# A change to a kernel

A Trainium2 kernel in raw Bass. Each change is traced through the code before it is run; then its result is given, and at the end why.

## The inputs

From the reference program:

~~~python
kernel_name = 'mk_lm_tower_d1_tok_ids1024_r4_bd6b4f'
~~~

The reference program's inputs, by name, type and shape:

~~~text
x: int32 [64, 128]
L0_tok_tw0: float32 [64, 256]
L0_tok_tw1: float32 [448, 256]
L0_tok_tw2: float32 [3584, 256]
L0_tok_tw3: float32 [46161, 256]
L0_tok_ts0: float32 [1, 256]
L0_tok_ts1: float32 [1, 256]
L0_tok_ts2: float32 [1, 256]
L0_tok_ts3: float32 [1, 256]
L0_attn_norm1_w: float32 [256]
L0_attn_in_proj_w: float32 [1064, 256]
L0_attn_conv_w: float32 [544, 1, 4]
L0_attn_conv_b: float32 [544]
L0_attn_A_param: float32 [8, 16]
L0_attn_dt_bias: float32 [8]
L0_attn_D_skip: float32 [8]
L0_attn_out_proj_w: float32 [256, 512]
L0_attn_out_proj_b: float32 [256]
L0_attn_norm2_w: float32 [256]
L0_attn_fc1_w: float32 [1024, 256]
L0_attn_fc1_b: float32 [1024]
L0_attn_fc2_w: float32 [256, 1024]
L0_attn_fc2_b: float32 [256]
L0_ffn_weight_int8: int8 [256, 256]
L0_ffn_weight_scale: float32 [256, 1]
L0_ffn_bias: float32 [256]
~~~

## The kernel

This version passes the check below. Parts that the changes do not touch are left out, as marked.

~~~python
from contextlib import ExitStack
import concourse.bass as bass
from concourse import mybir
from concourse.alu_op_type import AluOpType as ALU
ACT = mybir.ActivationFunctionType
AX = mybir.AxisListType
F32 = mybir.dt.float32
BF16 = mybir.dt.bfloat16
I32 = mybir.dt.int32
I8 = mybir.dt.int8
P = 128
SEQS, LEN, D = 64, 128, 256
KD = D // P
G = 4
GROUPS = SEQS // G
TOK = G * LEN
# ... lines 17 to 21 left out
TAPS = 4
# ... lines 23 to 39 left out
MAGIC = 12582912.0
# ... lines 41 to 48 left out
        self.sem, self.per = sem, per
    def at(self, g, k=None):
        return g * self.per + (self.per if k is None else k)
def build(nc, a, out):
    with ExitStack() as ctx:
        def sb(name, shape, dt=F32):
            return ctx.enter_context(nc.sbuf_tensor(name, shape, dt))
        def sem(name):
            return ctx.enter_context(nc.semaphore(name))
        def signal(name, per):
            return Signal(sem(name), per)
# ... lines 60 to 64 left out
        w_q = sb("w_q", [P, KD, D], BF16)
        ident = sb("ident", [P, P])
        ident_b = sb("ident_b", [P, P], BF16)
# ... lines 68 to 78 left out
        mu3 = sb("mu3", [P, SEQS])
# ... lines 80 to 87 left out
        def cn(name, rows=slice(0, P)):
            s, n = where[name]
            return cols[rows, s:s + n]
        bank = [ctx.enter_context(nc.psum_tensor(f"bank{i}", [P, 512], F32)) for i in range(8)]
# ... lines 92 to 112 left out
        def dve_scale_pair(dve, n):
            dve.wait_ge(gathered[2 * n // GATHERS], 16 * GATHERS)
            dve.wait_ge(ts_row, n + 1)
            dve.tensor_tensor(h[:, 2 * n * D:(2 * n + 2) * D], pair_bank[n % len(pair_bank)][:, :],
                              h[:, 2 * n * D:(2 * n + 2) * D], ALU.mult).then_inc(ts_used, 1)
        LATE_WEIGHTS = ((w_fc1, "w_fc1"), (w_out, "w_out"), (w_fc2, "w_fc2"), (fc2_b, "fc2_b"), (out_b, "out_b"))
        def rows(g, j=0, n=1):
            return h[:, bass.ds((g * G + j) * D, n * D)]
        with ExitStack() as part:
            def tmp(name, shape, dt=F32):
                return part.enter_context(nc.sbuf_tensor(name, shape, dt))
# ... lines 124 to 159 left out
            def _(sp):
                sp.dma_start(ids[:], a["ids_t"]).then_inc(ids_in, 16)
                sp.dma_start(ts4[:], a["ts"]).then_inc(const_in, 16)
                sp.dma_start(tsb[:], a["ts_rows"]).then_inc(const_in, 16)
                sp.dma_start(cols[:], a["cols"]).then_inc(const_in, 16)
                sp.dma_start(ident[:], a["ident"]).then_inc(const_in, 16)
                for n, (src, np_, nr, _) in enumerate(tiles):
                    if n >= RING:
                        sp.wait_ge(tile_read, n - RING + 1)
                    sp.dma_start(ring[n % RING][0:np_, 0:nr, :], src).then_inc(rows_in[n % RING], 16)
                for dst, name in LATE:
                    sp.dma_start(dst[:], a[name]).then_inc(w_late, 16)
            @block.gpsimd
            def _(pool):
# ... lines 174 to 182 left out
            def _(act):
# ... lines 184 to 194 left out
                for q in range(QUADS):
# ... lines 196 to 199 left out
                    act.activation(hot4[:, q % 2, :], bank[2 + q % 2][0:4, :], ACT.Copy).then_inc(hot_rows, 1)
# ... lines 201 to 209 left out
            def _(pe):
# ... lines 211 to 234 left out
                pe.transpose(bank[2][0:4, 0:P], tmax[:], ident[:]).then_inc(maxT, 1)
                pe.wait_ge(max_step, 3)
                pe.wait_ge(ones_made, 1)
                pe.matmul(bank[3][:, 0:4], ones[0:4, :], diag[:], start=True, stop=True).then_inc(maxT, 1)
            @block.vector
            def _(dve):
# ... lines 241 to 250 left out
                dve.tensor_scalar(hot[:, :, 0], ge[:, 1, :], -1.0, 1.0, ALU.mult, ALU.add).then_inc(hot_made, 1)
                for i in (1, 2):
                    dve.tensor_tensor(hot[:, :, i], ge[:, i, :], ge[:, i + 1, :], ALU.subtract).then_inc(hot_made, 1)
                dve.tensor_copy(hot[:, :, 3], ge[:, 3, :]).then_inc(hot_made, 1)
                dve.tensor_scalar(tok[:, 2, :], ge[:, 1, :], MAGIC, None, ALU.mult).then_inc(hot_made, 1)
# ... lines 256 to 260 left out
                dve.tensor_tensor(small[:, 2:4], small[:, 2:4], small[:, 0:2], ALU.add).then_inc(newton, 1)
# ... lines 262 to 272 left out
                def fold_rows(np_, tier, t, r0, nr):
                    acc = peak[0:np_, tier - 1, 0:nr, :]
# ... lines 275 to 312 left out
                dve.tensor_reduce(tmaxr[:, 0:1], bank[2][0:4, 0:P], AX.X, ALU.max).then_inc(max_step, 1)
                dve.wait_ge(max_step, 2)
                dve.tensor_scalar(diag[:], ident[0:4, 0:4], tmaxr[:, 0:1], None, ALU.mult).then_inc(max_step, 1)
                n = 4
                dve.wait_ge(maxT, 2)
                dve.tensor_scalar(small[:, 4:8], bank[3][:, 0:4], 1e-8, None, ALU.max).then_inc(tok_step, 1)
# ... lines 319 to 333 left out
        def sb(name, shape, dt=F32):
            return stage.enter_context(nc.sbuf_tensor(name, shape, dt))
# ... lines 336 to 368 left out
        half = sb("half", [P, G])
# ... lines 370 to 453 left out
        def dve_split_bias(dve):
            whole, rest, b3 = out_b, utok[:, 1, 0:D], bias3
# ... lines 456 to 460 left out
            dve.tensor_copy(b3[:], whole[:]).then_inc(halved, 1)
            dve.wait_ge(halved, 1)
            dve.tensor_tensor(rest[64:P], whole[64:P], b3[64:P], ALU.subtract).then_inc(halved, 1)
# ... lines 464 to 466 left out
            dve.tensor_tensor(rest[96:P], rest[96:P], b3[96:P], ALU.subtract).then_inc(halved, 1)
            dve.wait_ge(halved, 4)
            dve.tensor_copy(b3[96:P], rest[96:P]).then_inc(halved, 1)
        def pe_out_bias(pe, dst):
            pe.matmul(dst[:, :].rearrange("p (j c) -> p j c", j=2), pick[:],
                      bias3[:].unsqueeze(1).to_broadcast([P, 2, D]), start=True, stop=False,
                      skip_group_check=True)
        def dve_quantise(dve, g):
            tk = lambda i, j: tok[:, i, bass.ds(g * G + j, 1)]
            for j in range(G):
                dve.tensor_scalar(rows(g, j), rows(g, j), tk(0, j), tk(2, j), ALU.mult, ALU.add).then_inc(quant.sem, 1)
# ... lines 478 to 481 left out
        def dve_row_stats(dve, g):
# ... lines 483 to 491 left out
            dve.tensor_scalar(lnst[:, 0, :], mv[:, :, 1], 1e-5, None, ALU.add).then_inc(bn.sem, 1)
            dve.tensor_scalar(lnst[:, 3, :], mv[:, :, 1], 1.0 + 1e-6, 1e-11, ALU.mult, ALU.add).then_inc(bn.sem, 1)
            dve.tensor_scalar(lnst[:, 1, :], mv[:, :, 0], -1.0, None, ALU.mult).then_inc(bn.sem, 1)
        def pool_norm_factors(pool, g):
# ... lines 496 to 498 left out
            pool.tensor_tensor(lnst[:, 2, :], lnst[:, 0, :], half[:, 0:G], ALU.pow).then_inc(ln.sem, 1)
            pool.tensor_tensor(lnst[:, 6, :], lnst[:, 3, :], half[:, 0:G], ALU.pow).then_inc(ln.sem, 1)
            pool.wait_ge(ln.sem, ln.at(g, 2))
            pool.tensor_tensor(lnst[:, 7, :], lnst[:, 6, :], lnst[:, 1, :], ALU.mult).then_inc(ln.sem, 1)
            pool.tensor_copy(rs1[:, bass.ds(g * G, G)], lnst[:, 2, :]).then_inc(ln.sem, 1)
            pool.tensor_tensor(off1[:, bass.ds(g * G, G)], lnst[:, 1, :], lnst[:, 2, :], ALU.mult).then_inc(ln.sem, 1)
        def act_norm_rows(act, g):
# ... lines 506 to 510 left out
            for j in range(G):
                act.activation(xr[:, j, :], rows(g, j), ACT.Identity, bias=lnst[:, 7, j:j + 1],
                               scale=lnst[:, 6, j:j + 1]).then_inc(xr_ready.sem, 1)
# ... lines 514 to 524 left out
        def act_rows_T(act, g):
            for k in range(KD):
# ... lines 527 to 531 left out
                act.activation(xT[:, k, :], tb[k][:, :], ACT.Copy).then_inc(xT_ready.sem, 1)
# ... lines 533 to 547 left out
        def act_small_in(act, g):
# ... lines 549 to 554 left out
            act.activation(dt[:], dt_raw, ACT.Identity, bias=c("dt_bias")).then_inc(dt_in.sem, 1)
            act.activation(soft[:], dt_raw, ACT.Abs, bias=c("dt_bias")).then_inc(dt_in.sem, 1)
        def act_small_dt(act, g):
            act.preload_act_table_set("natural_log_exp_and_others")
            act.wait_ge(dt_in.sem, dt_in.at(g))
            act.activation(soft[:], soft[:], ACT.Exp, scale=-1.0).then_inc(dt_act.sem, 1)
            act.wait_ge(dt_act.sem, dt_act.at(g, 1))
            act.activation(soft[:], soft[:], ACT.Ln, bias=1.0).then_inc(dt_act.sem, 1)
# ... lines 563 to 567 left out
        def act_small_norm(act, g):
            act.wait_ge(ss_mm.sem, ss_mm.at(g))
            act.activation(bsq[:], tb[1][:, LEN:2 * LEN], ACT.Identity, bias=c("eps6")).then_inc(nrm_act.sem, 1)
        def act_small_rsqrt(act, g):
# ... lines 572 to 574 left out
            act.activation(nrm[:], nrm[:], ACT.Exp, scale=-0.5).then_inc(nrm_act.sem, 1)
        def dve_conv_small(dve, g):
            dve.wait_ge(tap0.sem, tap0.at(g))
            for i in range(1, TAPS):
                if i > 1:
                    dve.wait_ge(cv.sem, cv.at(g, i - 1))
                dve.scalar_tensor_tensor(bc[:, i:], tb[0][:, 0:LEN - i], c("bc_tap", TAPS - 1 - i), bc[:, i:],
                                         ALU.mult, ALU.add).then_inc(cv.sem, 1)
        def pe_ss(pe, g):
            pe.wait_ge(bc_sq.sem, bc_sq.at(g))
            pe.matmul(tb[1][:, LEN:2 * LEN], norm_sum[:], bsq[:], start=True, stop=True).then_inc(ss_mm.sem, 1)
# ... lines 586 to 591 left out
        def dve_bc(dve, g):
# ... lines 593 to 599 left out
            dve.scalar_tensor_tensor(nrm[:], bcd[:], 1.5, nrm[:], ALU.add, ALU.mult).then_inc(nrm_dve.sem, 1)
            dve.wait_ge(nrm_dve.sem, nrm_dve.at(g, 3))
            dve.tensor_tensor(bcd[:], bc[:], nrm[:], ALU.mult).then_inc(bc_ready.sem, 1)
        def sp_replicate(sp, g):
            sp.wait_ge(d_ready.sem, d_ready.at(g))
            if since(g):
                sp.wait_ge(d_in.sem, d_in.at(g - 1))
                sp.wait_ge(x_ready.sem, x_ready.at(g - 1))
            for j in range(G):
                sp.dma_start(d_rows[:, j, :], dd[SMALL * j:SMALL * j + HEADS, :]).then_inc(d_stored.sem, 16)
            sp.wait_ge(d_stored.sem, d_stored.at(g))
# ... lines 611 to 616 left out
            sp.wait_ge(bc_ready.sem, bc_ready.at(g))
            if since(g):
                sp.wait_ge(b_in.sem, b_in.at(g - 1))
                sp.wait_ge(c_in.sem, c_in.at(g - 1))
            for j in range(G):
                sp.dma_start(bc_rows[:, j, :], bcd[SMALL * j:SMALL * (j + 1), :]).then_inc(bc_stored.sem, 16)
            sp.wait_ge(bc_stored.sem, bc_stored.at(g))
            if since(g):
                sp.wait_ge(bk_ready.sem, bk_ready.at(g - 1))
                sp.wait_ge(kq.sem, kq.at(g - 1))
# ... lines 627 to 630 left out
        def act_rep(act, g, hgs):
# ... lines 632 to 636 left out
            for hg in hgs:
                for part, w in ((0, "omega"), (1, "neg_omega")):
                    act.activation(X2[:, :, part, hg * SC:(hg + 1) * SC], chunks(d_rep[:, hg, :]), ACT.Copy,
                                   scale=c(w, hg)).then_inc(x_ready.sem, 1)
# ... lines 641 to 649 left out
        def pool_recurrence(pool, g, steps):
# ... lines 651 to 656 left out
            for t in steps:
# ... lines 658 to 661 left out
                pool.tensor_tensor(Gs[:, t + 1, :, :], Gs[:, t, :, :], stp[:], ALU.add).then_inc(rec.sem, 1)
        def dve_last_steps(dve, g):
            for t in range(POOL_STEPS, CL):
# ... lines 665 to 667 left out
                dve.tensor_tensor(Gs[:, t + 1, :, :], Gs[:, t, :, :], stp[:], ALU.add).then_inc(rec.sem, 1)
        def dve_first_products(dve):
# ... lines 670 to 676 left out
            def spare(i, n):
                return qf[:, i * 512:i * 512 + n * 2 * LANES].rearrange("p (n a l) -> p n a l", a=2, l=LANES)
# ... lines 679 to 681 left out
            dve.tensor_tensor(im[2], X2[:, 0::2, :, :], X2[:, 1::2, :, :], ALU.add).then_inc(pair, 1)
            dve.wait_ge(pair, 1)
            dve.tensor_scalar(re[2], re[2], 1.0, None, ALU.add).then_inc(pair, 1)
            done = 3
            for k in (2, 4):
# ... lines 687 to 695 left out
                dve.tensor_tensor(im[2 * k], im[2 * k], spare(1, n), ALU.add).then_inc(pair, 1)
                dve.wait_ge(pair, done + 4)
                dve.tensor_tensor(re[2 * k], re[2 * k], cross, ALU.subtract).then_inc(pair, 1)
                done += 6
            for t in range(0, CL, 8):
# ... lines 701 to 707 left out
                dve.tensor_tensor(Gs[:, t + 8:t + 9, :, :], spare(0, 1), spare(1, 1), ALU.add).then_inc(pair, 1)
                done += 3
            for k in (4, 2):
# ... lines 711 to 717 left out
                dve.tensor_tensor(Gs[:, k:CL:2 * k, :, :], spare(0, n), spare(1, n), ALU.add).then_inc(pair, 1)
                done += 3
            dve.wait_ge(pair, done)
            dve.tensor_tensor(spare(0, CL // 2), X2[:, 0::2, :, :], Gs[:, 0:CL:2, ::-1, :], ALU.mult).then_inc(pair, 1)
# ... lines 722 to 734 left out
        def dve_keys(dve, g):
# ... lines 736 to 747 left out
            dve.tensor_tensor(rm_end[:], ends[:, 0, :], ends[:, 1, :], ALU.add).then_inc(kq.sem, 1)
# ... lines 749 to 758 left out
            dve.scalar_tensor_tensor(ends[:, 3, :], ends[:, 0, :], c("neg_part0"), ends[:, 3, :],
                                     ALU.mult, ALU.add).then_inc(kq.sem, 1)
# ... lines 761 to 771 left out
            dve.tensor_tensor(t1[:, 0], t1[:, 0], t1[:, 1], ALU.add).then_inc(kq.sem, 1)
# ... lines 773 to 777 left out
            dve.tensor_tensor(rm[:], sq4[:, :, 0, :], sq4[:, :, 1, :], ALU.add).then_inc(kq.sem, 1)
# ... lines 779 to 793 left out
        def act_u_tap0(act, g, tiles=range(UT)):
            for f in tiles:
# ... lines 796 to 798 left out
                act.activation(uT[:, f, :], pj[f][:, :], ACT.Identity, bias=c("u_bias", f),
                               scale=c("u_tap", f * TAPS + TAPS - 1)).then_inc(u_tap0.sem, 1)
        def dve_conv_u(dve, g, tiles):
            n = tiles[0] * (TAPS - 1)
            for i in range(1, TAPS):
                for f in tiles:
                    ps = pj[f][:, :].rearrange("p (s t) -> p s t", s=G)
                    acc = uT[:, f, :].rearrange("p (s t) -> p s t", s=G)
# ... lines 807 to 810 left out
                    dve.scalar_tensor_tensor(acc[:, :, i:], ps[:, :, 0:LEN - i],
                                             c("u_tap", f * TAPS + TAPS - 1 - i), acc[:, :, i:],
                                             ALU.mult, ALU.add).then_inc(u_cv.sem, 1)
# ... lines 814 to 848 left out
        def act_utok(act, g):
# ... lines 850 to 852 left out
            for j in range(G):
                act.wait_ge(u_T.sem, u_T.at(g, j + 1))
                act.activation(utok[:, j, :], tb[j % 2][:, :], ACT.Copy).then_inc(utok_ready.sem, 1)
        def act_layer_norm(act, g):
# ... lines 857 to 860 left out
            for j in range(G):
                act.activation(xl[:, j, :], rows(g, j), ACT.Identity, bias=off1[:, bass.ds(g * G + j, 1)],
                               scale=rs1[:, bass.ds(g * G + j, 1)]).then_inc(xl_ready.sem, 1)
        def dve_out_bias(dve, g):
            dve.wait_ge(xl_ready.sem, xl_ready.at(g))
            dve.tensor_tensor(xl[:], xl[:], out_b[:].unsqueeze(1).to_broadcast([P, G, D]), ALU.add) \
                .then_inc(xl_biased.sem, 1)
        def dve_fc2_bias(dve, g):
            dve.wait_ge(xl_ready.sem, xl_ready.at(g))
            dve.tensor_tensor(rows(g, 0, G).rearrange("p (j c) -> p j c", j=G),
                              rows(g, 0, G).rearrange("p (j c) -> p j c", j=G),
                              fc2_b[:].unsqueeze(1).to_broadcast([P, G, D]), ALU.add).then_inc(biased.sem, 1)
        score_bank = (tb[0], tb[1], pj[2], pj[3])
        def pe_scores(pe, g, hg):
# ... lines 875 to 883 left out
            for j in range(G):
                for ch in range(CH):
                    for hh in range(4):
                        own = slice(32 * hh, 32 * hh + 32)
                        t = j * LEN + ch * CL
# ... lines 889 to 891 left out
        def dve_mask(dve, g, hg, hh):
# ... lines 893 to 898 left out
            dve.tensor_tensor(MT[hh][:], score_bank[hh][:, :].rearrange("p (j t) -> p j t", j=G),
                              causal[:].rearrange("p c t -> p (c t)").unsqueeze(1).to_broadcast([P, G, LEN]),
                              ALU.mult).then_inc(m_ready.sem, 1)
        def pe_scan_out(pe, g, hg, pair):
            pe.wait_ge(m_ready.sem, m_ready.at(g, 4 * hg + (4 if hg and pair else 2 * pair + 2 + hg)))
            for j in range(G):
                for hh in (2 * pair, 2 * pair + 1):
                    head = 4 * hg + hh
                    last = pe.matmul(pj[head // 2][64 * (head % 2):64 * (head % 2) + 64, j * LEN:(j + 1) * LEN],
                                     utok[:, j, head * HP:(head + 1) * HP], MT[hh][:, j, :], start=True, stop=True)
            last.then_inc(y_mm.sem, 1)
        def dve_skip(dve, g, tiles):
            for f in tiles:
                dve.wait_ge(y_mm.sem, y_mm.at(g, f + 1))
                dve.scalar_tensor_tensor(uT[:, f, :], uT[:, f, :], c("d_skip", f), pj[f][:, :], ALU.mult, ALU.add) \
# ... lines 914 to 919 left out
        def pe_out(pe, g, bank, add_bias):
            pe.wait_ge(m_ready.sem, m_ready.at(g))
            if since(g) and bank is sbk:
# ... lines 923 to 925 left out
            for n in range(2):
                if add_bias:
                    pe_out_bias(pe, bank[n])
                for j in (2 * n, 2 * n + 1):
                    for f in range(UT):
                        if j == 0:
                            pe.wait_ge(yg_ready.sem, yg_ready.at(g, f + 1))
                        last = pe.matmul(bank[n][:, (j % 2) * D:(j % 2 + 1) * D], sz[:, f, j * LEN:(j + 1) * LEN],
                                         w_out[:, f, :], start=(f == 0 and not add_bias), stop=(f == UT - 1),
                                         skip_group_check=True)
                last.then_inc(o_mm.sem, 1)
        def dve_x2(dve, g, n, bank, biased_here):
# ... lines 938 to 942 left out
            dve.tensor_tensor(xl[:, 2 * n:2 * n + 2, :], bank[n][:, :].rearrange("p (j c) -> p j c", j=2),
                              xl[:, 2 * n:2 * n + 2, :], ALU.add).then_inc(x2_ready.sem, 1)
        def act_sum_squares(act, g, n):
# ... lines 946 to 948 left out
            for j in (2 * n, 2 * n + 1):
                act.activation(gl[n][:, (j % 2) * D:(j % 2 + 1) * D], xl[:, j, :], ACT.Square, scale=D ** -0.5,
                               accum_out=ssq[:, 0, j:j + 1]).then_inc(ssq_ready.sem, 1)
        def pool_rms(pool, g):
            pool.wait_ge(ssq_ready.sem, ssq_ready.at(g))
            pool.tensor_tensor(ssq[:, 1, :], ssq[:, 0, :], eps6[:], ALU.add).then_inc(rsq.sem, 1)
            pool.wait_ge(rsq.sem, rsq.at(g, 1))
            pool.tensor_tensor(ssq[:, 2, :], ssq[:, 1, :], half[:], ALU.pow).then_inc(rsq.sem, 1)
        def act_rms_rows(act, g, staged):
# ... lines 958 to 961 left out
            for j in range(G):
                act.activation(xr[:, j, :], xl[:, j, :], ACT.Copy, scale=ssq[:, 2, j:j + 1]).then_inc(xm_ready.sem, 1)
        def pe_mlp_T(pe, g):
            pe.wait_ge(xm_ready.sem, xm_ready.at(g))
            for k in range(KD):
                for j in range(G):
                    last = pe.matmul(sbk[k][:, j * LEN:(j + 1) * LEN], xr[:, j, k * P:(k + 1) * P], ident[:],
                                     start=(j == 0), stop=(j == G - 1), is_transpose=True, skip_group_check=True)
                last.then_inc(xm_T.sem, 1)
        def act_mlp_T(act, g):
            for k in range(KD):
                act.wait_ge(xm_T.sem, xm_T.at(g, k + 1))
                act.activation(mT[:, k, :], sbk[k][:, :], ACT.Copy).then_inc(xmT_ready.sem, 1)
        def act_seed(act, g):
            act.wait_ge(xmT_ready.sem, xmT_ready.at(g))
            act.wait_ge(x2_ready.sem, x2_ready.at(g))
            for n in range(2):
                act.activation(sbk[n][:, :].rearrange("p (j c) -> p j c", j=2), xl[:, 2 * n:2 * n + 2, :], ACT.Copy) \
                    .then_inc(seeded.sem, 1)
        def pe_fc1(pe, g, n, scanned):
# ... lines 982 to 988 left out
            for k in range(KD):
                last = pe.matmul(pj[n % 4][:, :], w_fc1[:, k, n * P:(n + 1) * P], mT[:, k, :],
                                 start=(k == 0), stop=(k == KD - 1))
            last.then_inc(f1_mm.sem, 1)
        def act_gelu(act, g, n):
# ... lines 994 to 998 left out
            act.activation(gl[n % LEAD][:], pj[n % 4][:, :], ACT.Gelu_apprx_tanh, bias=c("fc1_bias", n)) \
                .then_inc(gelu.sem, 1)
        def pe_fc2(pe, g, n):
# ... lines 1002 to 1004 left out
            for j in range(G):
                last = pe.matmul(sbk[j // 2][:, (j % 2) * D:(j % 2 + 1) * D], gl[n % LEAD][:, j * LEN:(j + 1) * LEN],
                                 w_fc2[:, n, :], start=False, stop=(n == FT - 1),
                                 skip_group_check=True)
# ... lines 1009 to 1011 left out
        def dve_h2(dve, g):
            dve.wait_ge(biased.sem, biased.at(g))
            for n in range(2):
                dve.wait_ge(f2_mm.sem, f2_mm.at(g, FT + n))
                dve.tensor_tensor(rows(g, 2 * n, 2), sbk[n][:, :], rows(g, 2 * n, 2), ALU.add) \
                    .then_inc(h2_ready.sem, 1)
        def dve_stats3(dve, g, j):
            if j == 0:
                dve.drain()
            dve.bn_stats(st3[:, j, :], rows(g, j)).then_inc(stats3.sem, 1)
        def dve_mean3(dve, g):
# ... lines 1023 to 1026 left out
            dve.tensor_copy(mu3[:, bass.ds(g * G, G)], mv3[:, :, 0]).then_inc(mu3_ready.sem, 1)
        def pool_rstd3(pool, g):
# ... lines 1029 to 1031 left out
            pool.tensor_tensor(lnst[:, 5, :], mv3[:, :, 1], eps5[:], ALU.add).then_inc(ln3.sem, 1)
            pool.wait_ge(ln3.sem, ln3.at(g, 1))
            pool.tensor_tensor(lnst[:, 5, :], lnst[:, 5, :], half[:, 0:G], ALU.pow).then_inc(ln3.sem, 1)
            pool.wait_ge(ln3.sem, ln3.at(g, 2))
            pool.tensor_tensor(back3[:], lnst[:, 5, :], minus[:], ALU.mult).then_inc(ln3.sem, 1)
            pool.tensor_copy(rs3[:, bass.ds(g * G, G)], lnst[:, 5, :])
# ... lines 1038 to 1040 left out
        def act_x3(act, g, staged):
# ... lines 1042 to 1045 left out
            for j in range(G):
                act.activation(tmp3[:, j, :], rows(g, j), ACT.Identity, bias=back3[:, j:j + 1],
                               scale=rs3[:, bass.ds(g * G + j, 1)]).then_inc(x3.sem, 1)
# ... lines 1049 to 1053 left out
        def dve_extremes(dve, g):
            ends3 = rows(g, 0, G).rearrange("p (j c) -> p j c", j=G)
# ... lines 1056 to 1059 left out
            dve.tensor_tensor(mx3[:], mx3[:], mv3[:, :, 0], ALU.subtract).then_inc(extreme, 1)
            dve.tensor_tensor(mn3[:], mv3[:, :, 0], mn3[:], ALU.subtract).then_inc(extreme, 1)
# ... lines 1062 to 1068 left out
        def turns(eng, turn):
# ... lines 1070 to 1073 left out
            with eng.Fori(4, GROUPS - 1) as g:
                turn(g, True, True, True, True, True)
            turn(GROUPS - 1, True, True, True, True, False)
            turn(GROUPS, False, True, True, True, False)
            turn(GROUPS + 1, False, False, True, True, False)
            turn(GROUPS + 2, False, False, False, True, False)
        def pe_warm(pe, dst, n):
            for _ in range(n):
                pe.matmul(dst[:, :], ident[:], w_out[:, 0:2, :].rearrange("p f c -> p (f c)"), start=True, stop=True,
                          skip_group_check=True)
        def pe_turn(pe):
            def turn(g, first, second, third, fourth, nxt):
# ... lines 1086 to 1092 left out
                if third:
                    if not second:
                        pe_warm(pe, pj[0], 5)
# ... lines 1096 to 1100 left out
                for n in range(FT + LEAD):
# ... lines 1102 to 1120 left out
                    if second and first and n == FT + 1:
                        if not third:
                            pe_warm(pe, sbk[0], 12)
                        pe_u_T(pe, p, g if first else None, 2)
                        pe_u_T(pe, p, g if first else None, 3)
                    if second and first and n == FT + 2:
                        pe_scores(pe, p, 0)
                        if not third:
                            pe_warm(pe, sbk[0], 4)
# ... lines 1130 to 1146 left out
                if not third and fourth:
                    pe_warm(pe, pj[0], 8)
            turns(pe, turn)
        def act_turn(act):
            def turn(g, first, second, third, fourth, nxt):
# ... lines 1152 to 1183 left out
                if fourth and third and not second:
                    act_x3(act, g - 3, GROUPS - 1)
# ... lines 1186 to 1215 left out
        def dve_turn(dve):
# ... lines 1217 to 1305 left out
            dve.memset(half[:], -0.5).then_inc(begun, 1)
# ... lines 1307 to 1327 left out
            pool_norm_factors(pool, 0)
            turns(pool, turn)
        with nc.Block() as block:
            @block.sync
            def _(sp):
                def turn(g, first, second, third, fourth, nxt):
                    if first:
                        sp_replicate(sp, g)
                turns(sp, turn)
            @block.tensor
            def _(pe):
                pe.wait_ge(w_late, 16 * len(LATE_WEIGHTS))
                pe_warm(pe, sbk[0], 10)
                pe.wait_ge(w_scaled, KD)
                pe.wait_ge(ts_used, PAIRS)
                pe_turn(pe)
            @block.scalar
            def _(act):
                act.wait_ge(w_late, 16 * len(LATE_WEIGHTS))
                for k in range(KD):
                    act.activation(w_fc1[:, k, :], w_fc1[:, k, :], ACT.Copy, scale=c("norm2", k)).then_inc(w_scaled, 1)
                act_turn(act)
            @block.vector
            def _(dve):
                dve_turn(dve)
            @block.gpsimd
            def _(pool):
                pool.wait_ge(begun, 1)
                pool.wait_ge(w_late, 16 * len(LATE_WEIGHTS))
                pool_turn(pool)
        stage.close()
# ... lines 1359 to 1415 stand in the diff
                pe.wait_ge(gm_max, 1)
# ... lines 1417 to 1521 stand in the diff
                dve.wait_ge(gm_T, 1)
                dve.tensor_reduce(xmax[0:1, 1:2], bank[0][0:1, 0:P], AX.X, ALU.max).then_inc(gm_max, 1)
                dve.wait_ge(gm_T, 2)
                dve.tensor_scalar(xmax[:, 2:3], bank[1][:, 0:1], 1.0 / 127.0, 1e-5, ALU.mult, ALU.max) \
                    .then_inc(xs_step, 1)
                dve.wait_ge(xs_step, 1)
                dve.reciprocal(xmax[:, 3:4], xmax[:, 2:3]).then_inc(xs_step, 1)
                dve.wait_ge(xs_step, 2)
                dve.tensor_scalar(rs_q[:], rs3[:], xmax[:, 3:4], None, ALU.mult).then_inc(xs_step, 1)
                dve.wait_ge(xs_step, 3)
# ... lines 1532 to 1575 stand in the diff
           L0_attn_fc2_w, L0_attn_fc2_b, L0_ffn_weight_int8, L0_ffn_weight_scale, L0_ffn_bias):
    import numpy as np
    import concourse.bacc as bacc
    from concourse.bass_utils import run_bass_kernel_spmd
    x = np.asarray(x)
    f = {n: np.asarray(v) for n, v in locals().items() if n.startswith("L0_")}
    def wide(w):
        return np.ascontiguousarray(w.reshape(-1, P, w.shape[1]).transpose(1, 0, 2))
    def tall(v):
        return v.reshape(-1, P).T
    def rows(v):
        return np.ascontiguousarray(np.broadcast_to(v.reshape(1, -1), (P, v.size)))
    def column(n):
        return np.zeros((P, n), np.float32)
    head, part, n = np.meshgrid(np.arange(4), np.arange(2), np.arange(NST), indexing="ij")
    head, part, n = head.ravel(), part.ravel(), n.ravel()
    A = f["L0_attn_A_param"]
    taps = f["L0_attn_conv_w"][:, 0, :]
    cols = {k: column(w) for k, w in COLUMNS}
    for hg in range(HG):
        cols["a_eff"][:, hg] = A[4 * hg + head, n]
    cols["norm1"][:] = tall(f["L0_attn_norm1_w"])
    cols["norm2"][:] = tall(f["L0_attn_norm2_w"])
    cols["bc_tap"][:] = np.tile(taps[DIN:], (G, 1))
    cols["bc_bias"][:, 0] = np.tile(f["L0_attn_conv_b"][DIN:], G)
    for j in range(G):
        cols["dt_bias"][SMALL * j:SMALL * j + HEADS, 0] = f["L0_attn_dt_bias"]
    cols["u_tap"][:] = taps[:DIN].reshape(UT, P, TAPS).transpose(1, 0, 2).reshape(P, UT * TAPS)
    cols["u_bias"][:] = tall(f["L0_attn_conv_b"][:DIN])
    cols["d_skip"][:] = tall(np.repeat(f["L0_attn_D_skip"], HP))
# ... lines 1606 to 1611 left out
    s, t = np.arange(P)[:, None, None], np.arange(LEN).reshape(1, CH, CL)
    ids = x.astype(np.int32) if x.dtype != np.int32 else x
    ts = np.concatenate([f[f"L0_tok_ts{i}"] for i in range(4)])
    arrays = {
# ... lines 1616 to 1618 left out
        "ts_rows": np.ascontiguousarray(np.broadcast_to(ts[None, 1:], (P, 3, D))),
        "cols": np.concatenate([cols[k] for k, _ in COLUMNS], axis=1),
        "ident": np.eye(P, dtype=np.float32),
# ... lines 1622 to 1627 left out
        "w_q": wide(f["L0_ffn_weight_int8"].T).view(np.int32),
        "out_b": rows(f["L0_attn_out_proj_b"]),
        "fc2_b": rows(f["L0_attn_fc2_b"]),
# ... lines 1631 to 1635 left out
    out = nc.dram_tensor("out", (SEQS, LEN, D), F32, kind="ExternalOutput").ap()
# ... lines 1637 to 1639 left out
~~~

## The check

Each version is built for the chip and then run in the instruction-level simulator with its race detector on. The run must end, and the outputs must be finite and agree with the reference within bounds. A version can fail by a data race, a semaphore race, a deadlock, NaN or inf, wrong values, a read of memory that it has not written, or a refusal by the build. The simulator fills memory that was never written with NaN and refuses most reads of bytes that still belong to an earlier tile.

## Change 1, to the kernel above

~~~diff
--- before.py
+++ after.py
@@ -1359,57 +1359,62 @@
         with ExitStack() as part:
             def tmp(name, shape, dt=F32):
                 return part.enter_context(nc.sbuf_tensor(name, shape, dt))
+            BUF = 4
+            DROWS = 2
+            AHEAD = 4
             f32q = [tmp(f"f32q{i}", [P, G, D]) for i in range(2)]
-            whole = [tmp(f"whole{i}", [P, G, D], BF16) for i in range(2)]
-            wholeT = [tmp(f"wholeT{i}", [P, KD, TOK], BF16) for i in range(2)]
+            whole = [tmp(f"whole{i}", [P, G, D], BF16) for i in range(BUF)]
+            wholeT = [tmp(f"wholeT{i}", [P, G, KD, LEN], BF16) for i in range(BUF)]
             accT = [tmp(f"accT{i}", [P, KD, TOK]) for i in range(2)]
-            res = [tmp(f"res{i}", [P, G, D]) for i in range(4)]
+            res = [tmp(f"res{i}", [P, G, D]) for i in range(BUF)]
             rs_q = tmp("rs_q", [P, SEQS])
             xmax = tmp("xmax", [P, 8])
             q_cols = tmp("q_cols", [P, 2, KD])
             off_q = tmp("off_q", [P, SEQS])
-            DROWS = G - 1
             q_cols_in = sem("q_cols_in")
             gm_max, gm_T, xs_step = sem("gm_max"), sem("gm_T"), sem("xs_step")
             rq = signal("rq", DROWS)
             centred = signal("centred", 1)
             rounded = signal("rounded", 2)
-            whole_T = signal("whole_T", 1)
-            wT_ready = signal("wT_ready", 1)
+            turned = [sem(f"turned{i}") for i in range(BUF)]
             acc_mm = signal("acc_mm", KD)
             accT_ready = signal("accT_ready", KD)
             out_T = signal("out_T", 2)
             res_ready = signal("res_ready", 2)
-            stored = [signal(f"stored{i}", 16) for i in range(2)]
+            stored = [sem(f"stored{i}") for i in range(BUF)]
             last_stored = sem("last_stored")
             out_v = out.rearrange("b t c -> t b c")
+            acc = [bank[2:4], bank[4:6]]
+            back = [bank[6:8], bank[0:2]]
+            def nth(g):
+                return 16 * (g // BUF + 1)
             block = part.enter_context(nc.Block())
-            def twice(eng, body):
-                body(0, 0, 0)
-                body(1, 1, 0)
-                with eng.Fori(1, GROUPS // 2) as i:
-                    body(i * 2, 0, i)
-                    body(i * 2 + 1, 1, i)
-            def later(i):
-                return not isinstance(i, int) or i > 0
             @block.sync
             def _(sp):
-                def store(g, b, i):
+                def turn_in(g):
+                    if g >= BUF:
+                        sp.wait_ge(acc_mm.sem, acc_mm.at(g - BUF))
+                    sp.wait_ge(rounded.sem, rounded.at(g))
+                    sp.dma_start(wholeT[g % BUF][:].rearrange("p j k t -> p (j k) t"),
+                                 whole[g % BUF][:].rearrange("p j c -> p (j c)"),
+                                 transpose=True).then_inc(turned[g % BUF], 16)
+                def store(g):
                     sp.wait_ge(res_ready.sem, res_ready.at(g))
-                    sp.dma_start(out_v[:, bass.ds(g * G, G), :], res[b][:]).then_inc(stored[b].sem, 16)
+                    sp.dma_start(out_v[:, g * G:(g + 1) * G, :], res[g % BUF][:]).then_inc(stored[g % BUF], 16)
                 sp.dma_start(q_cols[:], a["q_cols"]).then_inc(q_cols_in, 16)
-                store(0, 0, 0)
-                store(1, 1, 0)
-                with sp.Fori(1, GROUPS // 2 - 1) as i:
-                    store(i * 2, 0, i)
-                    store(i * 2 + 1, 1, i)
+                for g in range(GROUPS):
+                    turn_in(g)
+                    if g >= AHEAD:
+                        store(g - AHEAD)
+                for g in range(GROUPS - AHEAD, GROUPS - 2):
+                    store(g)
                 for g in (GROUPS - 2, GROUPS - 1):
                     for n in range(2):
                         sp.wait_ge(res_ready.sem, res_ready.at(g, n + 1))
                         sp.dma_start(out_v[:, g * G + 2 * n:g * G + 2 * n + 2, :],
-                                     res[2 + g % 2][:, 2 * n:2 * n + 2, :]).then_inc(last_stored, 16)
-                for b in range(2):
-                    sp.wait_ge(stored[b].sem, stored[b].at(GROUPS // 2 - 2))
+                                     res[g % BUF][:, 2 * n:2 * n + 2, :]).then_inc(last_stored, 16)
+                for g in range(GROUPS - BUF - 2, GROUPS - 2):
+                    sp.wait_ge(stored[g % BUF], nth(g))
                 sp.wait_ge(last_stored, 4 * 16)
             @block.tensor
             def _(pe):
@@ -1417,105 +1422,62 @@
                 pe.transpose(bank[0][0:1, 0:P], xmax[:, 0:1], ident[:]).then_inc(gm_T, 1)
                 pe.wait_ge(gm_max, 2)
                 pe.matmul(bank[1][:, 0:1], ones[0:1, :], xmax[0:1, 1:2], start=True, stop=True).then_inc(gm_T, 1)
-                rowsT = [bank[x][:, :].bitcast(BF16) for x in range(2)]
-                acc = [bank[2:4], bank[4:6]]
-                back = bank[6:8]
-                def turn_in(g, b):
-                    pe.wait_ge(rounded.sem, rounded.at(g))
-                    for k in range(KD):
-                        for j in range(G):
-                            last = pe.transpose(rowsT[b][:, k * TOK + j * LEN:k * TOK + (j + 1) * LEN],
-                                                whole[b][:, j, k * P:(k + 1) * P], ident_b[:])
-                    last.then_inc(whole_T.sem, 1)
-                def multiply(g, b, i):
-                    pe.wait_ge(wT_ready.sem, wT_ready.at(g))
-                    if later(i):
+                def multiply(g):
+                    pe.wait_ge(turned[g % BUF], nth(g))
+                    if g >= 2:
                         pe.wait_ge(accT_ready.sem, accT_ready.at(g - 2))
                     for n in range(KD):
                         for k in range(KD):
-                            last = pe.matmul(acc[b][n][:, :], w_q[:, k, n * P:(n + 1) * P], wholeT[b][:, k, :],
+                            last = pe.matmul(acc[g % 2][n][:, :], w_q[:, k, n * P:(n + 1) * P],
+                                             wholeT[g % BUF][:, :, k, :],
                                              start=(k == 0), stop=(k == KD - 1))
                         last.then_inc(acc_mm.sem, 1)
-                def turn_back(g, b, i):
+                def turn_back(g):
                     pe.wait_ge(accT_ready.sem, accT_ready.at(g))
-                    if later(i) or b:
-                        pe.wait_ge(res_ready.sem, res_ready.at(g - 1))
+                    if g >= 2:
+                        pe.wait_ge(res_ready.sem, res_ready.at(g - 2))
                     for half in range(2):
                         for j in (0, 1):
                             for n in range(KD):
                                 t = (2 * half + j) * LEN
-                                last = pe.transpose(back[half][:, j * D + n * P:j * D + (n + 1) * P],
-                                                    accT[b][:, n, t:t + LEN], ident[:])
+                                last = pe.transpose(back[g % 2][half][:, j * D + n * P:j * D + (n + 1) * P],
+                                                    accT[g % 2][:, n, t:t + LEN], ident[:])
                         last.then_inc(out_T.sem, 1)
-                pe_warm(pe, back[0], 2)
-                turn_in(0, 0)
-                turn_in(1, 1)
-                multiply(0, 0, 0)
-                turn_in(2, 0)
-                multiply(1, 1, 0)
-                turn_back(0, 0, 0)
-                turn_in(3, 1)
-                multiply(2, 0, 1)
-                turn_back(1, 1, 0)
-                with pe.Fori(2, GROUPS // 2 - 1) as i:
-                    turn_in(i * 2, 0)
-                    multiply(i * 2 - 1, 1, i)
-                    turn_back(i * 2 - 2, 0, i)
-                    turn_in(i * 2 + 1, 1)
-                    multiply(i * 2, 0, i)
-                    turn_back(i * 2 - 1, 1, i)
-                turn_in(GROUPS - 2, 0)
-                multiply(GROUPS - 3, 1, 1)
-                turn_back(GROUPS - 4, 0, 1)
-                turn_in(GROUPS - 1, 1)
-                multiply(GROUPS - 2, 0, 1)
-                turn_back(GROUPS - 3, 1, 1)
-                multiply(GROUPS - 1, 1, 1)
-                turn_back(GROUPS - 2, 0, 1)
-                turn_back(GROUPS - 1, 1, 1)
+                pe_warm(pe, acc[1][0], 12)
+                multiply(0)
+                multiply(1)
+                for g in range(2, GROUPS):
+                    turn_back(g - 2)
+                    pe_warm(pe, back[g % 2][0], 3)
+                    multiply(g)
+                turn_back(GROUPS - 2)
+                turn_back(GROUPS - 1)
             @block.scalar
             def _(act):
-                def centre(g, b, i):
-                    if later(i):
+                def centre(g):
+                    if g >= 2:
                         act.wait_ge(rounded.sem, rounded.at(g - 2))
-                    act.activation(f32q[b][:, G - 1, :], rows(g, G - 1), ACT.Identity,
-                                   bias=off_q[:, bass.ds(g * G + G - 1, 1)],
-                                   scale=rs_q[:, bass.ds(g * G + G - 1, 1)]).then_inc(centred.sem, 1)
-                def take_T(g, b, i):
-                    if later(i):
-                        act.wait_ge(acc_mm.sem, acc_mm.at(g - 2))
-                    act.wait_ge(whole_T.sem, whole_T.at(g))
-                    act.activation(wholeT[b][:].rearrange("p k t -> p (k t)"), bank[b][:, :].bitcast(BF16),
-                                   ACT.Copy).then_inc(wT_ready.sem, 1)
-                def scale(g, b, i):
-                    if later(i):
+                    for j in range(DROWS, G):
+                        s = g * G + j
+                        last = act.activation(f32q[g % 2][:, j, :], rows(g, j), ACT.Identity,
+                                              bias=off_q[:, s:s + 1], scale=rs_q[:, s:s + 1])
+                    last.then_inc(centred.sem, 1)
+                def scale(g):
+                    if g >= 2:
                         act.wait_ge(out_T.sem, out_T.at(g - 2))
                     for n in range(KD):
                         act.wait_ge(acc_mm.sem, acc_mm.at(g, n + 1))
-                        act.activation(accT[b][:, n, :], bank[2 * b + 2 + n][:, :], ACT.Identity,
+                        act.activation(accT[g % 2][:, n, :], acc[g % 2][n][:, :], ACT.Identity,
                                        scale=q_cols[:, 0, n:n + 1], bias=q_cols[:, 1, n:n + 1]) \
                             .then_inc(accT_ready.sem, 1)
                 act.wait_ge(q_cols_in, 16)
                 act.wait_ge(xs_step, 5)
-                centre(0, 0, 0)
-                centre(1, 1, 0)
-                take_T(0, 0, 0)
-                centre(2, 0, 1)
-                take_T(1, 1, 0)
-                scale(0, 0, 0)
-                centre(3, 1, 1)
-                take_T(2, 0, 1)
-                scale(1, 1, 0)
-                with act.Fori(2, GROUPS // 2) as i:
-                    centre(i * 2, 0, i)
-                    take_T(i * 2 - 1, 1, i)
-                    scale(i * 2 - 2, 0, i)
-                    centre(i * 2 + 1, 1, i)
-                    take_T(i * 2, 0, i)
-                    scale(i * 2 - 1, 1, i)
-                take_T(GROUPS - 1, 1, 1)
-                scale(GROUPS - 2, 0, 1)
-                scale(GROUPS - 1, 1, 1)
+                for g in range(AHEAD):
+                    centre(g)
+                for g in range(GROUPS):
+                    scale(g)
+                    if g + AHEAD < GROUPS:
+                        centre(g + AHEAD)
             @block.vector
             def _(dve):
                 dve.tensor_reduce(xmax[:, 0:1], gmax[:], AX.X, ALU.max).then_inc(gm_max, 1)
@@ -1532,44 +1494,34 @@
                 dve.scalar_tensor_tensor(off_q[:], mu3[:], -1.0, rs_q[:], ALU.mult, ALU.mult).then_inc(xs_step, 1)
                 dve.wait_ge(q_cols_in, 16)
                 dve.tensor_scalar(q_cols[:, 0, :], q_cols[:, 0, :], xmax[:, 2:3], None, ALU.mult).then_inc(xs_step, 1)
-                def round_rows(g, b, i):
+                def round_rows(g):
                     for j in range(DROWS):
-                        dve.tensor_scalar(f32q[b][:, j, :], rows(g, j), mu3[:, bass.ds(g * G + j, 1)],
-                                          rs_q[:, bass.ds(g * G + j, 1)], ALU.subtract, ALU.mult).then_inc(rq.sem, 1)
-                    if later(i):
-                        dve.wait_ge(whole_T.sem, whole_T.at(g - 2))
+                        s = g * G + j
+                        dve.tensor_scalar(f32q[g % 2][:, j, :], rows(g, j), mu3[:, s:s + 1],
+                                          rs_q[:, s:s + 1], ALU.subtract, ALU.mult).then_inc(rq.sem, 1)
+                    if g >= BUF:
+                        dve.wait_ge(turned[g % BUF], nth(g - BUF))
+                    dve.wait_ge(rq.sem, rq.at(g))
                     for n in range(2):
-                        dve.wait_ge(rq.sem, rq.at(g, min(DROWS, 2 * n + 2)))
                         if n:
                             dve.wait_ge(centred.sem, centred.at(g))
                         s = slice(2 * n, 2 * n + 2)
-                        dve.tensor_scalar(whole[b][:, s, :], f32q[b][:, s, :], MAGIC, MAGIC,
+                        dve.tensor_scalar(whole[g % BUF][:, s, :], f32q[g % 2][:, s, :], MAGIC, MAGIC,
                                           ALU.add, ALU.subtract).then_inc(rounded.sem, 1)
-                def add_rows(g, b, i, fresh=False):
-                    if later(i) and not fresh:
-                        dve.wait_ge(stored[b].sem, stored[b].at(i - 1))
+                def add_rows(g):
+                    if g >= BUF:
+                        dve.wait_ge(stored[g % BUF], nth(g - BUF))
                     for n in range(2):
                         dve.wait_ge(out_T.sem, out_T.at(g, n + 1))
-                        dve.tensor_tensor(res[b + 2 if fresh else b][:, 2 * n:2 * n + 2, :].rearrange("p j c -> p (j c)"),
-                                          bank[6 + n][:, :], rows(g, 2 * n, 2), ALU.add) \
+                        dve.tensor_tensor(res[g % BUF][:, 2 * n:2 * n + 2, :].rearrange("p j c -> p (j c)"),
+                                          back[g % 2][n][:, :], rows(g, 2 * n, 2), ALU.add) \
                             .then_inc(res_ready.sem, 1)
-                round_rows(0, 0, 0)
-                round_rows(1, 1, 0)
-                round_rows(2, 0, 1)
-                round_rows(3, 1, 1)
-                add_rows(0, 0, 0)
-                round_rows(4, 0, 2)
-                add_rows(1, 1, 0)
-                with dve.Fori(2, GROUPS // 2 - 1) as i:
-                    round_rows(i * 2 + 1, 1, i)
-                    add_rows(i * 2 - 2, 0, i - 1)
-                    round_rows(i * 2 + 2, 0, i + 1)
-                    add_rows(i * 2 - 1, 1, i - 1)
-                round_rows(GROUPS - 1, 1, 1)
-                add_rows(GROUPS - 4, 0, GROUPS // 2 - 2)
-                add_rows(GROUPS - 3, 1, GROUPS // 2 - 2)
-                add_rows(GROUPS - 2, 0, GROUPS // 2 - 1, True)
-                add_rows(GROUPS - 1, 1, GROUPS // 2 - 1, True)
+                for g in range(GROUPS):
+                    round_rows(g)
+                    if g >= AHEAD:
+                        add_rows(g - AHEAD)
+                for g in range(GROUPS - AHEAD, GROUPS):
+                    add_rows(g)
 def kernel(x, L0_tok_tw0, L0_tok_tw1, L0_tok_tw2, L0_tok_tw3, L0_tok_ts0, L0_tok_ts1, L0_tok_ts2, L0_tok_ts3,
            L0_attn_norm1_w, L0_attn_in_proj_w, L0_attn_conv_w, L0_attn_conv_b, L0_attn_A_param, L0_attn_dt_bias,
            L0_attn_D_skip, L0_attn_out_proj_w, L0_attn_out_proj_b, L0_attn_norm2_w, L0_attn_fc1_w, L0_attn_fc1_b,
~~~

### Trace

1. The diff, in order.
   - Buffers: `whole` and `wholeT` go from 2 to 4 slots. `wholeT` becomes [P, G, KD, LEN]. `DROWS` goes from 3 to 2. `res` is indexed by `g % BUF`.
   - Semaphores: `whole_T` and `wT_ready` go; `turned[4]` comes; `stored` becomes four plain semaphores. `acc` is banks 2-3 and 4-5; `back` becomes two pairs, banks 6-7 and 0-1.
   - SP: a transposing DMA `turn_in(g)` from `whole` to `wholeT`; stores lag by 4; the tail is rewritten.
   - PE: its `turn_in` goes; `multiply` waits on `turned`; `turn_back` uses `back[g % 2]`; new `pe_warm` calls, 12 at the start and 3 per trip.
   - ACT: `centre` does rows 2 and 3 with one increment; `take_T` goes.
   - DVE: `round_rows` and `add_rows` are re-indexed and unrolled.

2. Space and layout. `whole` and `wholeT` are 2048 bytes per partition per slot, so growth is 8 KiB in a part opened after `stage.close()`; a full total cannot be formed from the printed lines. Is the transposed layout the one the matmul wants? The source column is j*256 + k*128 + p, so 128-column block number j*2 + k lands at `(j k)`, and `wholeT[:, :, k, :]` yields 4 x 128 = 512 tokens in order j, t. The weight slice for k contracts over p. The values agree. The DMA is issued from SP, 2-byte, into SBUF, on 128 partitions, which is what the Trainium skill's DMA page asks of a crossbar transpose. All transposes come from one issuer, so two streams never meet.

3. `turned` counts. `nth(g)` = 16*(g//4 + 1): g=0 gives 16 on slot 0, g=4 gives 32, g=15 gives 64 on slot 3. Can two DMAs be in flight on one semaphore? `turn_in(4)` first waits `acc_mm.at(0)`, and `multiply(0)` waits `turned[0] >= 16`. So the earlier count is complete before the next increment. The same wait guards the overwriting of `wholeT[0]`.

4. `whole` reuse. `round_rows(4)` writes slot 0 after `dve.wait_ge(turned[g % BUF], nth(g - BUF))`, that is `turned[0] >= 16`, so the DMA has read it. `turn_in(g)` waits `rounded.at(g)` = 2(g+1), both halves. Closed.

5. `f32q`. DVE writes rows 0 and 1 and waits `rq.at(g)` = 2(g+1). ACT writes rows 2 and 3, with the increment only on the second activation. Could row 2 still be in flight when `centred` rises? The Trainium skill gives ScalarE a strict FIFO queue, and the increment sits on the last producer, so the sequence of rows supports the wait. For the reuse, `centre(g)` waits `rounded.at(g - 2)`; DVE's own overwrite of rows 0 and 1 follows its `rq.at(g - 1)` wait, whose increments sit on DVE instructions issued after its earlier read.

6. Deadlock. DVE does rounds 0 to 3; ACT supplies centres 0 to 3 first. `round_rows(4)` needs `centred` 5, which follows `scale(0)`, which needs `multiply(0)`, which needs `turned[0]`. All are issued earlier. A middle trip g=8 on SP: `store(4)` needs `add_rows(4)`, which follows `round_rows(8)` and needs `turn_back(4)`, which comes after `multiply(5)`, whose transpose is already issued. `turn_back(4)` needs `res_ready.at(2)`, and `add_rows(2)` follows `round_rows(6)`, which needs `scale(2)`. No cycle. In the tail, stores 12 and 13 follow turn 15; then 14 and 15 go to `last_stored`, 4 x 16. The closing waits over g = 10 to 13 use `nth` = 48, 48, 64, 64 on slots 2, 3, 0, 1, the counts that those slots receive.

7. `acc` and `accT`. `multiply(g)` waits `accT_ready.at(g - 2)` before reusing its bank pair. `scale(g)` waits `out_T.at(g - 2)` before overwriting `accT[g % 2]`. The twelve opening warm matmuls write `acc[1][0]`, bank 4, ahead of `multiply(1)` on the same engine, and `multiply` opens with `start=True`, so nothing of theirs survives.

8. `back` banks. `turn_back(g)` waits `res_ready.at(g - 2)`, so a pair is reused only after DVE has read it. Bank pair 0-1 is first written by `turn_back(1)`; the reads of banks 0 and 1 for `gm_max` and `xmax` precede `rs_q` on DVE by `xs_step` waits, and hence precede rounding and `turned`. Ordered.

9. The per-trip warm matmuls. The lines are

   `turn_back(g - 2)`
   `pe_warm(pe, back[g % 2][0], 3)`
   `multiply(g)`

   Which pair does `turn_back(g - 2)` fill? It uses `back[(g - 2) % 2]`, which is `back[g % 2]`. At g=2: `turn_back(0)` transposes into banks 6 and 7, then `pe_warm` writes all 512 columns of bank 6 three times, with `start=True`. At g=3: `turn_back(1)` fills banks 0 and 1, then the warm writes cover bank 0. At g=15: `turn_back(13)` fills banks 0 and 1, and bank 0 is overwritten. So the target is the freshly filled bank, not the idle one.

10. Does something make PE wait for DVE's read before the warm writes? Inside `turn_back(0)` and `turn_back(1)` there is no `res_ready` wait, and for later g the wait covers group g-4, not g-2. `pe_warm` has no wait, and `multiply`'s waits come after it. On the other side DVE does `dve.wait_ge(out_T.sem, out_T.at(g, n + 1))` and reads `back[g % 2][0][:, :]`. That wait is satisfied by the transposes, before the warm matmuls, which increment nothing. So the DVE read of bank 6 for group 0 and PE's warm writes to bank 6 have no ordering either way.

11. What follows on a schedule. For g=2, `add_rows(0)` comes after `round_rows(4)`, so the warm writes may well land before the read; the sum would then carry `w_out` values in place of the result, finite but wrong. On another schedule the two engines meet in one bank, which the Trainium skill's PSUM page gives as a collision between a TensorE write and a VectorE read. Either way the pair is unordered, on every trip from 2 to 15, and the race detector looks at the missing order directly.

12. Weighing. Buffers, counters and the transposed layout hold up. The unordered TensorE write against the VectorE read of `back[g % 2][0]` is present on every schedule and stands ahead of the final value comparison, where the same fault would show as wrong numbers. The forecast is a data race at the first warm matmul in the loop.

Verdict before the run: it fails with a data race (chance of passing: 3 in 100).

### Result

The version failed with a data race.

~~~text
PsumBankConflict: PSUM bank conflict (core 0): DVE READ(bank6) and the earlier PE WRITE(bank6) both use PSUM bank 6, partitions 0-31, and nothing orders them: the earlier instruction is PE instruction #3806 and engine DVE is only synchronized with PE instructions through #3799.
Prior Instruction I-7590 :  PE Matmult out=[dt.float32@bank6_set:[[512, 128], [1, 512]]] in=[dt.float32@w_out_set:[[1024, 128], [1, 512]], dt.float32@ident_set:[[128, 128], [1, 128]]] start_tensor_calc=True stop_tensor_calc=True tile_size=(128, 128) tile_position=(0, 0) 
Current Instruction I-8038 : DVE TensorTensor wait:S[out_T]>=1 out=[dt.float32@res0_set:[[1024, 128], [1, 512]]] in=[dt.float32@bank6_set:[[512, 128], [1, 512]], dt.float32@h_set:[[16384, 128], [1, 512]]] op=AluOpType.add  update:S[res_ready]++1
~~~

## Trying a fix

Steps 9 to 11 found this fault. The bank 6 write by PE instruction #3806, reading `w_out` and `ident`, is the warm matmul after `turn_back(g - 2)`; the DVE read into `res0`, with `out_T` at 1, is `add_rows(0)`, synchronized only through #3799.

~~~diff
--- before.py
+++ after.py
@@ -1449,5 +1449,5 @@
                 for g in range(2, GROUPS):
                     turn_back(g - 2)
-                    pe_warm(pe, back[g % 2][0], 3)
+                    pe_warm(pe, acc[g % 2][0], 3)
                     multiply(g)
                 turn_back(GROUPS - 2)
~~~

`turn_back(g - 2)` has already waited for `accT_ready.at(g - 2)`, so ACT has finished reading `acc[g % 2][0]` before the warm writes. `multiply(g)` then overwrites that bank with `start=True`, and ACT reads it only after `acc_mm`. No count or space total changes. The remaining risk is a fault that the early stop hid, such as the transposed layout or the single `centred` increment; both look sound on the printed lines. Chance of passing: 88 in 100.

The patched version passed the check.

The run confirms that the race is gone in the simulator and that the check finds no other fault behind it; the patched version was not run on a chip. The patch cures the fault: the three filler matmuls stay, in a bank whose reader PE has already waited for, and no wait is added. It gives up nothing of the change. The opening warm call already targets `acc[1][0]` and needs no mending.

## Why change 1 failed

The rule that decides the case is that a TensorE write must be ordered against another engine's read of the same bank in the same 32-partition quadrant. It comes from the message, and the PSUM page cited in step 11 agrees. Before the change the only filler call of this part, `pe_warm(pe, back[0], 2)`, stood ahead of every `turn_in` and `turn_back`, and `turn_back` itself waited for `res_ready.at(g - 1)` before refilling the pair.

The fault could also show on hardware: if the two accesses meet, the collision gives an error and bad reads, and a warm write landing first replaces the result with `w_out` values.

The trace in hindsight. Steps 9 and 10 decided it: the parity of `back[g % 2]` and the missing wait. Step 8's "a pair is reused only after DVE has read it" is false as worded: it holds for `turn_back`, while the warm matmuls reuse the first bank without waiting for that read on trips 2 to 15; steps 9 and 10 supply this. Step 12 points at the first warm matmul in the loop. After the last instruction that DVE has seen come four transposes of half 1 and three warm matmuls, seven in all, so the message names the third of that same call. The other counts recompute: 48, 48, 64, 64 in step 6, and 8 KiB in step 2. The patched version keeps the DMA transpose, the buffers and the counters, so its pass settles the layout, space and deadlock doubts of steps 2 to 7 for the simulator. Step 11's wrong-value outcome is not run.

To carry over. A filler matmul is a write like any other. Work out which bank its index names on each trip, and check that the write is ordered against every other engine's access to that bank and quadrant. Where the bank holds a result that is still wanted, the write must come after the last read of that result; a wait for the reader of an earlier result in the bank is not enough.
